# A change to a kernel

A Trainium2 kernel in raw Bass. Each change is traced through the code before it is run; then its result is given, and at the end why.

## The inputs

From the reference program:

~~~python
kernel_name = 'mk_sandwich_d2_jaxref_r8_e1aa6a'
~~~

The reference program's inputs, by name, type and shape:

~~~text
L0_attn_x: float32 [2, 1024, 512]
L0_attn_w_q: float32 [512, 512]
L0_attn_w_k: float32 [512, 512]
L0_attn_w_v: float32 [512, 512]
L0_attn_w_o: float32 [512, 512]
L0_ffn_gate_w: int32 [1376, 512]
L0_ffn_gate_s: float32 [1376, 1]
L0_ffn_up_w: int32 [1376, 512]
L0_ffn_up_s: float32 [1376, 1]
L0_ffn_down_w: int32 [512, 1376]
L0_ffn_down_s: float32 [512, 1]
L1_attn_Wqkv: float32 [512, 544]
L1_attn_Wo: float32 [512, 512]
L1_ffn_W: float32 [512, 512]
L1_ffn_b: float32 [512]
L1_ffn_A: float32 [8, 512, 16]
L1_ffn_B: float32 [8, 16, 512]
L1_ffn_p_scores: float32 [8]
~~~

## The kernel

This version passes the check below. Parts that the changes do not touch are left out, as marked.

~~~python
import itertools
from contextlib import ExitStack
import numpy as np
import concourse.bass as bass
from concourse import mybir
F32 = mybir.dt.float32
F32R = mybir.dt.float32r
BF16 = mybir.dt.bfloat16
I32 = mybir.dt.int32
ALU = mybir.AluOpType
ACT = mybir.ActivationFunctionType
AX = mybir.AxisListType
P = 128
BATCH, SEQ, D = 2, 1024, 512
TOK = BATCH * SEQ
# ... lines 16 to 20 left out
HEADS, HD = 32, 16
GH = 4
NG = HEADS // GH
ITS = BATCH * NG
HALF = 512
KT = SEQ // P
QT = HALF // P
SCALE = HD ** -0.5
# ... lines 29 to 31 left out
LN_EPS = 1e-5
ER = 128
CLAMP, NORM_EPS = 0.5, 1e-6
Q_PARTS = (0, 1, 0)
K_PARTS = (0, 0, 1)
MAIN = HD * len(Q_PARTS)
ALIBI = 4
SHIFT = 2
# ... lines 40 to 45 stand in the diff
        first = kt * P - half * HALF
        if causal and first >= HALF:
            break
# ... lines 49 to 56 stand in the diff
    return pe.matmul(out, left[1], right[0], start=False, stop=stop)
class Norm:
    def __init__(self, sb, ps, sems, tag, buffers=2, blocks=2):
        self.x = sb(f"x{tag}", [P, blocks, TB, D], F32)
        self.xn = sb(f"xn{tag}", [P, TB, D], F32)
        self.high = sb(f"xhT{tag}", [P, buffers, DC, BLK], F32R)
        self.low = sb(f"xlT{tag}", [P, buffers, DC, BLK], F32R)
        self.buffers, self.blocks = buffers, blocks
# ... lines 65 to 67 left out
        self.tp = ps(f"tp{tag}", [P, 2, DC, P], F32)
# ... lines 69 to 71 left out
        self.turned, self.high_out, self.ready = sems("xn_turned"), sems("xhT_ready"), sems("xT_ready")
# ... lines 73 to 75 left out
def load_block(sp, n, x, nb, free=None):
    if nb:
        sp.wait_ge(n.loaded, 16 * nb)
    if free:
        sp.wait_ge(*free)
    sp.dma_start(n.x[:, nb % n.blocks, :, :], x[BLK * nb:BLK * (nb + 1), :].rearrange("(t p) d -> p t d", p=P)
                 ).then_inc(n.loaded, 16)
def norm_stats(dve, n, nb):
# ... lines 84 to 90 left out
    dve.tensor_scalar(n.mv[:, :, 1], n.mv[:, :, 1], LN_EPS, None, ALU.add).then_inc(n.padded, 1)
def norm_apply(dve, n, nb):
# ... lines 93 to 95 left out
    if nb:
        dve.wait_ge(n.turned, TB * nb)
# ... lines 98 to 106 left out
def norm_turn(pe, n, ident, nb, tiles=range(TB)):
    for i in tiles:
# ... lines 109 to 112 left out
        for c in range(DC):
            ins = pe.transpose(n.tp[:, i % 2, c, :], n.xn[:, i, c * P:(c + 1) * P], ident[:, :])
        ins.then_inc(n.turned, 1)
def norm_high(act, n, nb, tiles=range(TB)):
    for i in tiles:
        t = TB * nb + i
        act.wait_ge(n.turned, t + 1)
        act.activation(n.high[:, nb % n.buffers, :, i * P:(i + 1) * P], n.tp[:, i % 2, :, :],
                       ACT.Copy).then_inc(n.high_out, 1)
# ... lines 122 to 128 left out
class Weights:
    def __init__(self, sb, sems, tag, aps):
        self.raw, self.high, self.low, self.order = {}, {}, {}, list(aps)
        self.aps = aps
        self.chunks = {k: ap.shape[0] // P for k, ap in aps.items()}
# ... lines 134 to 142 left out
    def split_high(self, act, keys):
        for k in keys:
            act.wait_ge(self.loaded[k], 16)
            for c in range(self.chunks[k]):
                act.activation(self.high[k][:, c, :], self.raw[k][:, c, :], ACT.Copy).then_inc(self.high_out, 1)
    def split_low(self, dve, keys):
        for k in keys:
            for c in range(self.chunks[k]):
                dve.wait_ge(self.high_out, self.count(k) - self.chunks[k] + c + 1)
# ... lines 152 to 154 left out
        return sum(self.chunks[o] for o in self.order[:self.order.index(k) + 1])
# ... lines 156 to 199 left out
    def __init__(self, sb, sems, tag, buffers=1):
# ... lines 201 to 234 left out
def project(nc, sb, ps, sems, tag, x, ident, w_aps, outputs, constants=(), copies=()):
# ... lines 236 to 238 left out
    ns, nv = len(splits), len(vs)
# ... lines 240 to 243 left out
    vrows = slice(outputs[vs[0]][2], P)
# ... lines 245 to 262 left out
    with nc.Block() as block:
        @block.sync
        def _(sp):
# ... lines 266 to 290 left out
        def _(dve):
            def lows(nb, which):
                for s in which:
# ... lines 294 to 296 left out
                    dve.wait_ge(hi_out, nb * ns + s + 1)
# ... lines 298 to 312 left out
        def _(pool):
# ... lines 314 to 318 left out
        def _(act):
            def copies(nb, us, first):
                for u in us:
# ... lines 322 to 325 left out
                    if turned_v and u == 0:
                        if not first:
                            act.wait_ge(made, nb * n_out)
                        act.activation(vt[vrows, :], acc[vrows, u % 6, :], ACT.Copy).then_inc(vt_out, 1)
                    if u in splits:
                        rows = slice(o[3], o[3] + o[4])
                        act.activation(parts[rows, splits.index(u), 0, :], acc[rows, u % 6, :], ACT.Copy,
                                       scale=o[5]).then_inc(hi_out, 1)
                    elif o[4]:
                        act.activation(vout[:, :, :], acc[:, u % 6, 0:TB * vwide].rearrange(
                            "p (t c) -> p t c", t=TB)[:, :, vwide // 2:], ACT.Copy).then_inc(v_out, 1)
                    else:
                        act.activation(vout[:, vs.index(u), :], acc[:, u % 6, :], ACT.Copy).then_inc(v_out, 1)
# ... lines 339 to 350 left out
        def _(pe):
            def products(nb, us, first):
                for u in us:
# ... lines 354 to 359 left out
                    bank = acc[:, u % 6, :]
                    if turned_v and u == 0 and not first:
                        pe.wait_ge(vt_out, nb)
                    if o[4] and u in vs:
                        pe.wait_ge(vt_out, nb + 1)
                        for t in range(TB):
                            ins = pe.transpose(bank[:, t * vwide:(t + 1) * vwide], vt[vrows, t * P:(t + 1) * P],
                                               ident[vrows, vrows])
                    elif u in splits:
                        for c in range(DC):
                            ins = split_product(pe, bank, w.parts(o[1], c, slice(o[2], o[2] + P)), n.parts(nb, c),
                                                c == 0, c == DC - 1)
                    else:
                        t = vs.index(u)
                        for c in range(DC):
                            ins = split_product(pe, bank, n.parts(nb, c, slice(t * P, (t + 1) * P)),
                                                w.parts(o[1], c, slice(o[2], o[2] + o[3])), c == 0, c == DC - 1)
                    ins.then_inc(made, 1)
            if constants:
                pe.wait_ge(const_loaded, 16 * len(constants))
            norm_turn(pe, n, ident, 0)
            for nb in range(NB):
                pe.wait_ge(n.ready, TB * (nb + 1))
                products(nb, range(0, 4), nb == 0)
# ... lines 384 to 480 stand in the diff
                    for half in range(2):
                        engine.dma_start(qst[dst, buf, half, :, :].bitcast(F32), qparts(a, it, u, half)).then_inc(stacks, 16)
                    engine.dma_start(kst[dst, buf, :, :].bitcast(F32), kparts(b, it, u)).then_inc(stacks, 16)
                if causal:
                    for half in range(2):
                        engine.dma_start(qst[SIDE * u + MAIN:SIDE * u + top, buf, half, :, :].bitcast(F32),
                                         bias_q(it, u, half)).then_inc(stacks, 16)
        @block.sync
# ... lines 489 to 693 stand in the diff
    recip = sb(f"recip{tag}", [P, HEADS], F32)
    on = sb(f"on{tag}", [P, D], F32)
    onh = sb(f"onhT{tag}", [P, 2, DC, P], F32R)
    onl = sb(f"onlT{tag}", [P, 2, DC, P], F32R)
    r = Residual(sb, sems, tag)
    a_ps = ps(f"a_ps{tag}", [P, 2, NG, P], F32)
    b_ps = ps(f"b_ps{tag}", [P, 2, DC, P], F32)
    y_ps = ps(f"y_ps{tag}", [P, 2, D], F32)
    x_loaded, turned, inverted, scaled = sems("x_loaded"), sems("o_turned"), sems("sums_inverted"), sems("o_scaled")
    back, high_out, ready, made = sems("o_turned_back"), sems("ohT_ready"), sems("oT_ready"), sems("y_made")
    with nc.Block() as block:
        @block.sync
        def _(sp):
# ... lines 707 to 723 left out
        def _(pe):
            def turn(t):
                if t >= 2:
                    pe.wait_ge(scaled, t - 1)
                for g in range(NG):
                    ins = pe.transpose(a_ps[:, t % 2, g, :], ot(t // (SEQ // P), g, t % (SEQ // P)), ident[:, :])
                ins.then_inc(turned, 1)
            def turn_back(t):
# ... lines 732 to 734 left out
                for c in range(DC):
                    ins = pe.transpose(b_ps[:, t % 2, c, :], on[:, c * P:(c + 1) * P], ident[:, :])
                ins.then_inc(back, 1)
# ... lines 738 to 740 left out
            for t in range(NT):
# ... lines 742 to 750 left out
                for c in range(DC):
                    ins = split_product(pe, y_ps[:, t % 2, :], (onh[:, t % 2, c, :], onl[:, t % 2, c, :]),
                                        w.parts("wo", c, slice(0, D)), c == 0, c == DC - 1)
                ins.then_inc(made, 1)
        @block.vector
        def _(dve):
            def scale(t):
                dve.wait_ge(turned, t + 1)
# ... lines 759 to 761 left out
                dve.reciprocal(recip[:, :], sums[:, :, HD]).then_inc(inverted, 1)
# ... lines 763 to 789 left out
        def _(act):
# ... lines 791 to 804 left out
        def _(pool):
# ... lines 806 to 809 left out
def gated_ffn(nc, sb, ps, sems, tag, x, x_out, ident, gate_w, gate_s, up_w, up_s, down_w, down_s):
# ... lines 811 to 847 left out
    first, second = (0, 1), (2, 3)
    later = {0: (4, 5), 1: (6, 7), 2: (8,), 3: (9, 10), 4: (11,), 5: (12, 13), 6: (14,), 7: (15, 16), 8: (17,), 9: (18,)}
# ... lines 850 to 858 left out
    with nc.Block() as block:
        @block.sync
        def _(sp):
# ... lines 862 to 961 left out
        def _(pe):
# ... lines 963 to 978 left out
            for nb in range(NB):
                pe.wait_ge(n.ready, TB * (nb + 1))
                for j, k in enumerate(frows):
                    c = nb * FT + j
                    for w, bank, old, made in ((wg, g_ps, silu_out, g_made), (wu, u_ps, h_out, u_made)):
# ... lines 984 to 987 left out
                        for d in range(DC):
                            cols = slice(j * P, j * P + k)
                            ins = split_product(pe, bank[0:k, :], (w[0][:, d, cols], w[1][:, d, cols]),
# ... lines 991 to 999 left out
def adapter_ffn(nc, sb, ps, sems, tag, x, out, ident, w_ap, b_ap, a_ap, bm_ap, p_ap):
# ... lines 1001 to 1003 left out
    scores = sb(f"scores{tag}", [ER, 1], F32)
# ... lines 1005 to 1018 left out
    with nc.Block() as block:
        @block.sync
        def _(sp):
# ... lines 1022 to 1032 left out
        def _(pool):
# ... lines 1034 to 1036 left out
        def _(act):
# ... lines 1038 to 1042 left out
            for nb in range(NB):
# ... lines 1044 to 1055 left out
                for i in range(TB):
# ... lines 1057 to 1065 left out
                    act.activation(m[:, nb % 2, i, :], m_ps[:, t % 2, :], ACT.Copy).then_inc(m_out, 1)
# ... lines 1067 to 1080 left out
        def _(dve):
            def join(nb):
                dve.wait_ge(roots, nb + 1)
                dve.tensor_scalar(gamma[:, 0, :], norms[:, nb % 2, 1, :], NORM_EPS, None, ALU.add).then_inc(g_steps, 1)
# ... lines 1085 to 1092 left out
                for i in range(TB):
                    dve.scalar_tensor_tensor(out=r.tile(nb, i), in0=m[:, nb % 2, i, :], scalar=gamma[:, 2, i:i + 1],
                                             in1=r.tile(nb, i), op0=ALU.mult, op1=ALU.add).then_inc(joined, 1)
# ... lines 1096 to 1102 left out
            for nb in range(NB):
# ... lines 1104 to 1112 left out
                for i in range(TB):
# ... lines 1114 to 1117 left out
                    dve.tensor_tensor(r.tile(nb, i), z_ps[:, t % 2, :], bias[:, :], ALU.add).then_inc(z_out, 1)
# ... lines 1119 to 1130 left out
        def _(pe):
            norm_turn(pe, n, ident, 0)
            for nb in range(NB):
# ... lines 1134 to 1138 left out
                for c in range(DC):
                    ins = split_product(pe, u_ps[:, :], w.parts("a", c, slice(0, ER)), n.parts(nb, c),
                                        c == 0, c == DC - 1)
                ins.then_inc(u_made, 1)
                if nb == 0:
                    pe.wait_ge(w.ready, w.count("bm"))
                for i in range(TB):
# ... lines 1146 to 1149 left out
                    for c in range(DC):
                        ins = split_product(pe, z_ps[:, t % 2, :], n.parts(nb, c, cols),
                                            w.parts("w", c, slice(0, D)), c == 0, c == DC - 1)
                    ins.then_inc(z_made, 1)
                    pe.wait_ge(u_out, nb + 1)
                    if t >= 2:
                        pe.wait_ge(m_out, t - 1)
                    split_product(pe, m_ps[:, t % 2, :], (uh[:, nb % 2, cols], ul[:, nb % 2, cols]),
                                  w.parts("bm", 0, slice(0, D)), True, True).then_inc(m_made, 1)
# ... lines 1159 to 1170 stand in the diff
        bias_copy = nc.dram_tensor("bias_copy", (NG, SIDES, ALIBI, 2, GS * HALF), F32, kind="Internal").ap()
        v_rows = [nc.dram_tensor("v_rows0", (ITS, P, KT, GH * HD), F32, kind="Internal").ap(),
                  nc.dram_tensor("v_rows1", (BATCH, P, KT, HD), F32, kind="Internal").ap()]
        def one(i):
            return slice(i, i + 1) if isinstance(i, int) else bass.ds(i, 1)
        def store_parts(scratch, j):
            def to(nb, s):
# ... lines 1178 to 1191 left out
        def phase():
            ctx, mine = ExitStack(), []
            phases[0] += 1
            number = phases[0]
            def sb(name, shape, dt):
                return ctx.enter_context(nc.sbuf_tensor(name, shape, dt))
            def ps(name, shape, dt):
                return ctx.enter_context(nc.psum_tensor(name, shape, dt))
            def sems(name):
                mine.append(nc.alloc_semaphore(f"{name}_{number}"))
                return mine[-1]
            def give_back():
                nc.clear_and_free_semaphores(mine)
                nc.all_engine_barrier()
            ctx.callback(give_back)
            return ctx, sb, ps, sems
        out0 = [("split", "q", j * P, 0, P, SCALE, store_parts(q_parts[0], j)) for j in range(DC)]
        out0 += [("split", "k", j * P, 0, P, 1.0, store_parts(k_parts[0], j)) for j in range(DC)]
        out0 += [("v", "v", 0, D, False, store_v0) for _ in range(TB)]
        kv = HEADS * HD + 2 * HD - P
# ... lines 1212 to 1218 stand in the diff
            with ctx:
                if layer == 0:
                    project(nc, sb, ps, sems, "A", xs[0], ident, {"q": w_q, "k": w_k, "v": w_v}, out0, consts, copied)
                else:
                    project(nc, sb, ps, sems, "F", xs[2], ident, {"qkv": wqkv}, out1)
            with ExitStack() as kept:
                tag = "BG"[layer]
                oT = kept.enter_context(nc.sbuf_tensor(f"oT{tag}", [P, ITS, 2, HALF], F32))
                def ot(it, half):
                    if isinstance(it, int):
                        return oT[:, it, half, :]
                    return oT[:, bass.ds(it, 1), half, :].rearrange("p a t -> p (a t)")
                def heads_q(c, it, u, half):
                    v = q_parts[layer].rearrange("c i (u j d) (f t) -> c i u f d j t", u=SIDES, d=HD, f=2)
                    return v[c, one(it), u, half].rearrange("i d j t -> (i d) j t")
                def heads_k(c, it, u):
                    if layer:
                        return k_parts[1][c, one(it // NG)].rearrange("b d (j t) -> (b d) j t", j=1)
                    v = k_parts[0].rearrange("c i (u j d) t -> c i u d j t", u=SIDES, d=HD)
                    return v[c, one(it), u].rearrange("i d j t -> (i d) j t")
                def v_of(it):
                    return v_rows[layer][one(it // NG if layer else it)].rearrange("i p k c -> (i p) k c")
                def bias_q(it, u, half):
# ... lines 1242 to 1249 stand in the diff
                with ctx:
                    output(nc, sb, ps, sems, "CH"[layer], xs[2 * layer], xs[2 * layer + 1], ident, o_tile, (w_o, wo1)[layer])
            ctx, sb, ps, sems = phase()
            with ctx:
                if layer == 0:
                    gated_ffn(nc, sb, ps, sems, "D", xs[1], xs[2], ident, gate_w, gate_s, up_w, up_s, down_w, down_s)
# ... lines 1256 to 1262 stand in the diff
    def parts(a):
# ... lines 1264 to 1273 stand in the diff
    q_rows = np.stack(parts(slopes[:, None] * ones) + parts(-slopes[:, None] * pos[None, :]))
# ... lines 1275 to 1282 stand in the diff
    from concourse.bass_utils import run_bass_kernel_spmd as _run
    a = {k: np.asarray(v) for k, v in inputs.items()}
    def columns(v):
        return np.pad(v.reshape(FF), (0, FT * P - FF)).reshape(FT, P).T
    arrays = {
        "x": a["L0_attn_x"].reshape(TOK, D),
        "w_q": a["L0_attn_w_q"].T, "w_k": a["L0_attn_w_k"].T, "w_v": a["L0_attn_w_v"].T, "w_o": a["L0_attn_w_o"].T,
        "gate_w": a["L0_ffn_gate_w"].T, "gate_s": columns(a["L0_ffn_gate_s"]), "up_w": a["L0_ffn_up_w"].T,
        "up_s": columns(a["L0_ffn_up_s"]), "down_w": a["L0_ffn_down_w"].T,
        "down_s": np.broadcast_to(a["L0_ffn_down_s"].reshape(1, D), (P, D)),
        "wqkv": a["L1_attn_Wqkv"], "wo1": a["L1_attn_Wo"], "w1": a["L1_ffn_W"].T,
# ... lines 1294 to 1300 left out
    for name, v in arrays.items():
        v = np.ascontiguousarray(v)
        in_map[f"in_{name}"] = v
        args.append(nc.dram_tensor(f"in_{name}", v.shape, mybir.dt.from_np(v.dtype), kind="ExternalInput").ap())
    args.append(nc.dram_tensor("out_0", (TOK, D), F32, kind="ExternalOutput").ap())
# ... lines 1306 to 1308 left out
~~~

## The check

Each version is built for the chip and then run in the instruction-level simulator with its race detector on. The run must end, and the outputs must be finite and agree with the reference within bounds. A version can fail by a data race, a semaphore race, a deadlock, NaN or inf, wrong values, a read of memory that it has not written, or a refusal by the build. The simulator fills memory that was never written with NaN and refuses most reads of bytes that still belong to an earlier tile.

## Change 1, to the kernel above

~~~diff
--- before.py
+++ after.py
@@ -40,6 +40,10 @@
 SIDE = 64
 SIDES = P // SIDE
 GS = GH // SIDES
+LEAD = 3
+FIXED = 140
+LOWEST = -3.0e38
+JUNK = 8
 def widths(causal, half):
     out = []
     for kt in range(KT):
@@ -49,8 +53,6 @@
         diagonal = causal and first >= 0
         out.append((first if diagonal else 0, diagonal))
     return out
-def settle(engine, passed):
-    engine.sem_inc(passed, 1)
 def split_product(pe, out, left, right, start, stop):
     pe.matmul(out, left[0], right[0], start=start, stop=False)
     pe.matmul(out, left[0], right[1], start=False, stop=False)
@@ -384,97 +386,111 @@
                 if nb < NB - 1:
                     norm_turn(pe, n, ident, nb + 1)
                 products(nb, range(4, n_out), nb == 0)
-def attention(nc, sb, ps, sems, tag, causal, qparts, kparts, vrows, ot, ident, halves, masks, fixed_k, bias_q):
+def attention(nc, sb, ps, sems, tag, causal, qparts, kparts, vrows, ot, ident, ramp, halves, masks, fixed_k, bias_q):
     bias_rows = ALIBI if causal else 0
     top = MAIN + bias_rows
     rows = top + SHIFT
     kh = 1 if causal else GS
     vh = 1 if causal else GH
+    ring, n_st = 4, 3
     qst = sb(f"q_stack{tag}", [P, 3, 2, GS, HALF], F32R)
     kst = sb(f"k_stack{tag}", [P, 3, kh, SEQ], F32R)
     vload = sb(f"v_load{tag}", [P, KT, vh, HD], F32)
-    vone = sb(f"v_ones{tag}", [P, KT, vh, 2 * HD], F32)
-    probs = sb(f"probs{tag}", [P, 16, HALF], F32)
+    vone = sb(f"v_ones{tag}", [P, 2, KT, vh, 2 * HD], F32)
+    probs = sb(f"probs{tag}", [P, ring * GH, HALF], F32)
     maxes = sb(f"maxes{tag}", [P, 2, GH * QT], F32)
+    junk = sb(f"junk{tag}", [P, JUNK, SEQ], BF16) if causal else None
     mrow = sb(f"mrow{tag}", [GH * QT, P], F32)
     mparts = sb(f"mparts{tag}", [GH * QT, SHIFT, P], F32R)
-    s_ps = ps(f"s_ps{tag}", [P, 2, SEQ], F32)
-    st_ps = ps(f"st_ps{tag}", [P, 3, HALF], F32)
+    s_ps = ps(f"s_ps{tag}", [P, 4, HALF], F32)
+    st_ps = ps(f"st_ps{tag}", [P, n_st, HALF], F32)
     o_ps = ps(f"o_ps{tag}", [P, HALF], F32)
     stacks, v_in, v_set, fixed = sems("stacks_loaded"), sems("v_loaded"), sems("v_spread"), sems("fixed_rows")
     scored, maxed = sems("row_scores_ready"), sems("row_max_ready")
     st_made, st_used = sems("key_scores_ready"), sems("key_scores_used")
     m_high, m_parts, m_rows = sems("max_high"), sems("max_parts_ready"), sems("max_rows_ready")
     pv_done, o_out = sems("probs_used"), sems("o_copied")
-    passed, sp_passed = sems("pool_passed"), sems("sp_passed")
     def side(h):
         return SIDE * (h // GS)
-    steps = [(half, kt, *w) for half in range(2) for kt, w in enumerate(widths(causal, half))]
-    n_steps = len(steps)
-    first_of = [next(i for i, s in enumerate(steps) if s[0] == half) for half in range(2)]
+    def key_width(half, qt):
+        return (half * QT + qt + 1) * P if causal else SEQ
+    TURNS = 2 * ITS
+    UNITS = GH * QT
+    steps = [(it, half, kt, *w) for it in range(ITS) for half in range(2) for kt, w in enumerate(widths(causal, half))]
+    first_of = [next(i for i, s in enumerate(steps) if 2 * s[0] + s[1] == t) for t in range(TURNS)] + [len(steps)]
     by_side = [h for j in range(GS) for h in range(j, GH, GS)]
-    row_units = [[(half, qt, h) for qt in range(QT) for h in by_side] for half in range(2)]
-    units_at = [[] for _ in steps]
-    for half in range(2):
-        mine = [i for i, s in enumerate(steps) if s[0] == half]
-        mine = mine[:-1] if causal and half else mine
-        for n, unit in enumerate(row_units[half]):
-            units_at[mine[n * len(mine) // len(row_units[half])]].append((half * GH * QT + n, *unit))
-    turn_at = [f + (0 if causal else 1) for f in first_of]
-    def beside(units):
-        left = [[h for h in range(GH) if side(h) == side(u * GS)] for u in range(SIDES)]
-        out = []
-        for _, _, _, h in units:
-            other = left[1 - h // GS]
-            share = GH // len(units) if len(units) < GH else 1
-            out.append([other.pop(0) for _ in range(min(share, len(other)))])
-        return out, [h for pair in itertools.zip_longest(*left) for h in pair if h is not None]
-    takes = []
-    for i, s in enumerate(steps):
-        heads, rest = beside(units_at[i])
-        takes += [("exp", i, h) for h in [h for hs in heads for h in hs] + rest]
-        if i == turn_at[s[0]]:
-            takes.append(("max", s[0], 0))
-    where = {t: n for n, t in enumerate(takes)}
-    n_takes = len(takes)
-    def is_last(it, k=1):
-        return isinstance(it, int) and it >= ITS - k
-    def bank_of(n):
-        return n % 3
-    skipped = where[("max", 1, 0)]
-    def taken(it, n):
-        return 1 + n_takes * it + n + 1 - (1 if is_last(it) and n >= skipped else 0)
-    def used_before(it, n):
-        m = max(x for x in range(-n_takes, n) if bank_of(x % n_takes) == bank_of(n)
-                and not (is_last(it) and x == skipped))
-        if m < 0:
-            return max(1 + n_takes * it + m + 1, 1) if isinstance(it, int) else 1 + n_takes * it + m + 1
-        return taken(it, m)
-    def last_exp(it, i):
-        return taken(it, max(where[("exp", i, h)] for h in range(GH)))
-    def max_take(n):
-        group, half = n
-        if half == 1:
-            return taken(group, where[("max", 0, 0)])
-        if isinstance(group, int) and group == 0:
-            return 1
-        return taken(group - 1, where[("max", 1, 0)])
-    ring = 4
+    units = [(t, qt, h) for t in range(TURNS) for qt in range(QT) for h in by_side]
+    def plan_units():
+        work = [key_width(t % 2, qt) + FIXED for t, qt, _ in units]
+        done = list(itertools.accumulate(work))
+        group = first_of[2]
+        per_step = done[2 * UNITS - 1] / group
+        ahead = max(done[UNITS * (t + 1) - 1] - per_step * max(first_of[t] - LEAD, 0) for t in range(1, 3))
+        ahead = max(ahead, done[UNITS - 1])
+        at = [[] for _ in steps]
+        before = []
+        for n, d in enumerate(done):
+            i = int(-(-(d - ahead) // per_step)) - 1
+            (before if i < 0 else at[min(i, len(steps) - 1)]).append(n)
+        return before, at
+    before, units_at = plan_units()
+    slot_of, slot_before = [], []
+    holder, at = {}, 0
+    for n, (t, qt, h) in enumerate(units):
+        wide = 2 if key_width(t % 2, qt) > HALF else 1
+        at += at % wide
+        banks = [(at + j) % 4 for j in range(wide)]
+        slot_of.append(banks[0])
+        slot_before.append(max(holder.get(b, -1) for b in banks))
+        holder.update({b: n for b in banks})
+        at += wide
+    def row_parts(t, qt):
+        width = key_width(t % 2, qt)
+        return [(a, min(a + HALF, width)) for a in range(0, width, HALF)]
+    def step_order(i):
+        _, _, _, first, diagonal = steps[i]
+        chunks = [(n, k) for n in units_at[i] for k in range(len(row_parts(*units[n][:2])))]
+        keys = [[], []]
+        for h in range(GH):
+            keys[h // GS] += [("key", h)] + [("mask", h, a) for a in range(2) if diagonal]
+        n_rows, n_keys = max(len(chunks), 1), len(keys[0]) + len(keys[1])
+        out, free = [], [0, 0]
+        while chunks or any(keys):
+            row_side = units[chunks[0][0]][2] // GS if chunks else None
+            u = 0 if free[0] <= free[1] else 1
+            if row_side != u and not keys[u]:
+                u = 1 - u
+            rows_left, keys_left = len(chunks) / n_rows, (len(keys[0]) + len(keys[1])) / n_keys
+            if row_side == u and (rows_left >= keys_left or not keys[u]):
+                n, k = chunks.pop(0)
+                out.append(("row", n, k))
+                a, b = row_parts(*units[n][:2])[k]
+                cost = b - a
+            else:
+                out.append(keys[u].pop(0))
+                cost = HALF - first if out[-1][0] == "key" else SIDE * (out[-1][2] + 1)
+            free[u] = max(free[u], min(free)) + cost
+        return out
+    def heads_of(i):
+        last = ("mask", 1) if steps[i][4] else ("key",)
+        return [item[1] for item in step_order(i) if item[:1] + item[2:] == last]
+    turn_after = {}
+    for t in range(TURNS):
+        i = max([j for j, ns in enumerate(units_at) if any(units[n][0] == t for n in ns)], default=-1)
+        if i >= 0:
+            turn_after[i + 1] = turn_after.get(i + 1, []) + [t]
+    early_turns = [t for t in range(TURNS) if not any(t in ts for ts in turn_after.values())]
+    takes = [("max", t, 0) for t in early_turns]
+    for i in range(len(steps)):
+        takes += [("exp", i, h) for h in heads_of(i)]
+        takes += [("max", t, 0) for t in turn_after.get(i, ())]
+    where = {take: n for n, take in enumerate(takes)}
+    exps_of = [[where["exp", i, h] for h in range(GH)] for i in range(len(steps))]
     n_loads = 16 * SIDES * (3 * len(Q_PARTS) + (2 if causal else 0))
     n_rows = 16 * SHIFT * SIDES
-    loop = range(1, ITS - 3)
-    assert len(loop) % 3 == 0 and n_steps % ring == 0
-    def run(engine, body):
-        body(0, 0, False)
-        with engine.Fori(0, len(loop) // 3) as i:
-            for r in range(3):
-                body(3 * i + 1 + r, (1 + r) % 3, True)
-        for it in range(ITS - 3, ITS):
-            body(it, it % 3, True)
-    def key_width(half, qt):
-        return (half * QT + qt + 1) * P if causal else SEQ
     with nc.Block() as block:
-        def load_stacks(engine, it, buf, sides=range(SIDES)):
+        def load_stacks(engine, it, sides=range(SIDES)):
+            buf = it % 3
             for u in sides:
                 for r, (a, b) in enumerate(zip(Q_PARTS, K_PARTS)):
                     dst = slice(SIDE * u + HD * r, SIDE * u + HD * r + HD)
@@ -489,205 +505,194 @@
         def _(sp):
             def load_v(it):
                 sp.dma_start(vload[:, :, :, :].rearrange("p k h d -> p k (h d)"), vrows(it)).then_inc(v_in, 16)
-            def max_rows(n, half, buf):
-                sp.wait_ge(m_parts, n + 1)
+            def max_rows(t):
+                it, half = divmod(t, 2)
+                sp.wait_ge(m_parts, t + 1)
+                if t:
+                    sp.wait_ge(m_rows, n_rows * t)
                 for p in range(SHIFT):
                     for u in range(SIDES):
                         row = SIDE * u + top + p
-                        sp.dma_start(qst[row:row + 1, buf, half, :, :].rearrange("r h (q c) -> r (h q) c", c=P).bitcast(F32),
+                        sp.dma_start(qst[row:row + 1, it % 3, half, :, :].rearrange("r h (q c) -> r (h q) c", c=P).bitcast(F32),
                                      mparts[GS * QT * u:GS * QT * (u + 1), p, :].bitcast(F32)).then_inc(m_rows, 16)
-            def body(it, buf, before):
-                if before:
-                    sp.wait_ge(st_made, 1 + n_takes * it)
-                max_rows(2 * it + 1, 1, buf)
-                if not is_last(it, 2):
-                    sp.wait_ge(stacks, n_loads * (it + 2))
-                    settle(sp, sp_passed)
-                    load_stacks(sp, it + 2, (buf + 2) % 3)
-                if not is_last(it):
-                    sp.wait_ge(v_set, it + 2)
-                    settle(sp, sp_passed)
-                    load_v(it + 1)
-                if not is_last(it):
-                    max_rows(2 * it + 2, 0, (buf + 1) % 3)
-            load_stacks(sp, 0, 0, range(0, 1))
+            load_stacks(sp, 0, range(0, 1))
             load_v(0)
             sp.wait_ge(stacks, n_loads)
-            load_stacks(sp, 1, 1)
-            max_rows(0, 0, 0)
-            run(sp, body)
-            sp.wait_ge(m_rows, n_rows * 2 * ITS)
+            load_stacks(sp, 1)
+            for it in range(ITS):
+                max_rows(2 * it)
+                if it:
+                    sp.wait_ge(st_made, max(exps_of[first_of[2 * it] - 1]) + 1)
+                if it and it < ITS - 1:
+                    sp.wait_ge(stacks, n_loads * (it + 1))
+                    load_stacks(sp, it + 1)
+                if it < ITS - 1:
+                    sp.wait_ge(v_set, it + 2)
+                    load_v(it + 1)
+                max_rows(2 * it + 1)
+            sp.wait_ge(m_rows, n_rows * TURNS)
         @block.gpsimd
         def _(pool):
-            def spread(it, before):
+            def spread(it):
                 pool.wait_ge(v_in, 16 * (it + 1))
-                if before:
-                    pool.wait_ge(pv_done, n_steps * it)
-                    settle(pool, passed)
-                pool.tensor_copy(vone[:, :, :, 0:HD], vload[:, :, :, :]).then_inc(v_set, 1)
-            def split_max(n, turned):
-                pool.wait_ge(st_used, max_take(turned))
-                settle(pool, passed)
-                pool.wait_ge(m_high, n + 1)
+                if it >= 2:
+                    pool.wait_ge(pv_done, first_of[2 * (it - 1)])
+                pool.tensor_copy(vone[:, it % 2, :, :, 0:HD], vload[:, :, :, :]).then_inc(v_set, 1)
+            def split_max(t):
+                pool.wait_ge(m_high, t + 1)
+                pool.wait_ge(st_used, where["max", t, 0] + 1)
                 pool.tensor_tensor(mparts[:, 1, :], mrow[:, :], mparts[:, 0, :].bitcast(F32),
                                    ALU.subtract).then_inc(m_parts, 1)
-            def body(it, before, last):
-                spread(it, before)
-                split_max(2 * it + 1, (it, 1))
-                if not last:
-                    split_max(2 * it + 2, (it + 1, 0))
             for u in range(SIDES):
                 pool.dma_start(kst[SIDE * u + MAIN:SIDE * u + rows, :, :, :].rearrange("r b h t -> r (b h) t"), fixed_k[
                     ALIBI - bias_rows:, :].rearrange("r (b t) -> r b t", b=1).broadcast_to(
                     [rows - MAIN, 3 * kh, SEQ])).then_inc(fixed, 16)
-            pool.memset(vone[:, :, :, :], 1.0).then_inc(v_set, 1)
+            pool.memset(vone[:, :, :, :, :], 1.0).then_inc(v_set, 1)
             pool.wait_ge(v_set, 1)
-            split_max(0, (0, 0))
-            body(0, False, False)
-            with pool.Fori(1, ITS - 1) as it:
-                body(it, True, False)
-            body(ITS - 1, True, True)
+            spread(0)
+            for t in early_turns:
+                split_max(t)
+            for i, (it, half, kt, *_) in enumerate(steps):
+                for t in turn_after.get(i, ()):
+                    split_max(t)
+                if i - first_of[2 * it] == 1 and it < ITS - 1:
+                    spread(it + 1)
         @block.scalar
         def _(act):
-            def take_max(n, bank):
-                if n is not None:
-                    act.wait_ge(m_rows, n_rows * n)
-                act.activation(mparts[:, 0, :], st_ps[0:GH * QT, bank, 0:P], ACT.Copy, scale=-1.0).then_inc(m_high, 1)
-                act.activation(mrow[:, :], st_ps[0:GH * QT, bank, 0:P], ACT.Copy, scale=-1.0).then_inc(st_used, 1)
-            def body(it, before, last):
-                for n, (kind, i, h) in enumerate(takes):
-                    if kind == "max" and last and i == 1:
-                        continue
-                    act.wait_ge(st_made, taken(it, n))
-                    if kind == "max":
-                        take_max(2 * it + 1 + i, bank_of(n))
-                        continue
-                    first = steps[i][2]
-                    if where[("exp", i, h)] == min(where[("exp", i, o)] for o in range(GH)) and (before or i >= ring):
-                        act.wait_ge(pv_done, n_steps * it + i - ring + 1)
-                    act.activation(probs[:, (i % ring) * GH + h, first:HALF], st_ps[:, bank_of(n), first:HALF],
+            def take_max(t):
+                n = where["max", t, 0]
+                act.wait_ge(st_made, n + 1)
+                if t:
+                    act.wait_ge(m_rows, n_rows * t)
+                turned = st_ps[0:UNITS, n % n_st, 0:P]
+                act.activation(mparts[:, 0, :], turned, ACT.Copy, scale=-1.0).then_inc(m_high, 1)
+                act.activation(mrow[:, :], turned, ACT.Copy, scale=-1.0).then_inc(st_used, 1)
+            def exps(i):
+                first = steps[i][3]
+                order = heads_of(i)
+                for h in order:
+                    n = where["exp", i, h]
+                    act.wait_ge(st_made, n + 1)
+                    if h == order[0] and i >= ring:
+                        act.wait_ge(pv_done, i - ring + 1)
+                    act.activation(probs[:, (i % ring) * GH + h, first:HALF], st_ps[:, n % n_st, first:HALF],
                                    ACT.Exp).then_inc(st_used, 1)
-            load_stacks(act, 0, 0, range(1, SIDES))
-            act.wait_ge(st_made, 1)
-            take_max(None, 2)
-            body(0, False, False)
-            with act.Fori(1, ITS - 1) as it:
-                body(it, True, False)
-            body(ITS - 1, True, True)
+            def copy_o(t):
+                act.wait_ge(pv_done, first_of[t + 1])
+                act.activation(ot(*divmod(t, 2)), o_ps[:, :], ACT.Copy).then_inc(o_out, 1)
+            load_stacks(act, 0, range(1, SIDES))
+            for t in early_turns:
+                take_max(t)
+            for i, (it, half, kt, *_) in enumerate(steps):
+                exps(i)
+                if causal and kt == 0 and i:
+                    copy_o(2 * it + half - 1)
+                for t in turn_after.get(i, ()):
+                    take_max(t)
+            if causal:
+                copy_o(TURNS - 1)
         @block.vector
         def _(dve):
-            def maximum(group, n, half, qt, h):
-                dve.wait_ge(scored, 2 * GH * QT * group + n + 1)
-                dve.reduce_max(maxes[:, half, h * QT + qt:h * QT + qt + 1],
-                               s_ps[:, n % 2, 0:key_width(half, qt)], AX.X).then_inc(maxed, 1)
-            def copy_o(it, half):
-                dve.wait_ge(pv_done, n_steps * it + (first_of[1] if half == 0 else n_steps))
-                dve.tensor_copy(ot(it, half), o_ps[:, :]).then_inc(o_out, 1)
-            def body(it, before, last):
-                for i in range(n_steps):
-                    for n, half, qt, h in units_at[i] if not last else ():
-                        if n == half * GH * QT:
-                            dve.wait_ge(st_made, max_take((it, half)))
-                        maximum(it + 1, n, half, qt, h)
-                    if i == 0 and before:
-                        copy_o(it - 1, 1)
-                    if i == first_of[1]:
-                        copy_o(it, 0)
-            for half in range(2):
-                for n, (_, qt, h) in enumerate(row_units[half]):
-                    maximum(0, half * GH * QT + n, half, qt, h)
-            body(0, False, False)
-            with dve.Fori(1, ITS - 1) as it:
-                body(it, True, False)
-            body(ITS - 1, True, True)
-            copy_o(ITS - 1, 1)
+            def maximum(n):
+                t, qt, h = units[n]
+                width = key_width(t % 2, qt)
+                if n % UNITS == 0 and t >= 2:
+                    dve.wait_ge(st_made, where["max", t - 2, 0] + 1)
+                dve.wait_ge(scored, n + 1)
+                scores = s_ps[:, :, :].rearrange("p b c -> p (b c)")[:, HALF * slot_of[n]:HALF * slot_of[n] + width]
+                out = maxes[:, t % 2, h * QT + qt:h * QT + qt + 1]
+                if causal:
+                    if n >= JUNK and n % (JUNK // 2) == 0:
+                        dve.wait_ge(maxed, n - JUNK // 2)
+                    dve.tensor_tensor_reduce(junk[:, n % JUNK, 0:width], scores, ramp[:, SEQ - width:SEQ], 1.0, LOWEST, ALU.add,
+                                             ALU.max, out).then_inc(maxed, 1)
+                else:
+                    dve.reduce_max(out, scores, AX.X).then_inc(maxed, 1)
+            def copy_o(t):
+                dve.wait_ge(pv_done, first_of[t + 1])
+                dve.tensor_copy(ot(*divmod(t, 2)), o_ps[:, :]).then_inc(o_out, 1)
+            for n in before:
+                maximum(n)
+            for i, (it, half, kt, *_) in enumerate(steps):
+                for n in units_at[i]:
+                    maximum(n)
+                if not causal and kt == 0 and i:
+                    copy_o(2 * it + half - 1)
+            if not causal:
+                copy_o(TURNS - 1)
         @block.tensor
         def _(pe):
-            def masked_out(out, u, which):
-                at = slice(SIDE * u, SIDE * (u + 1))
-                for a in range(2):
-                    lo, hi = (SIDE * a, P) if which == 0 else (0, SIDE * (a + 1))
-                    ins = pe.matmul(out[:, lo:hi], halves[at, a, :], masks[at, which, a, lo:hi],
-                                    start=False, stop=a == 1)
-                return ins
-            def row_parts(half, qt):
-                width = key_width(half, qt)
-                return [(a, min(a + HALF, width)) for a in range(0, width, HALF)]
-            def row_scores(group, buf, n, half, qt, h, part):
-                a, b = row_parts(half, qt)[part]
-                last = b == key_width(half, qt)
-                if part == 0 and not (isinstance(group, int) and group == 0 and n < 2):
-                    pe.wait_ge(maxed, 2 * GH * QT * group + n - 1)
+            def row_scores(n, part):
+                t, qt, h = units[n]
+                it, half = divmod(t, 2)
+                a, b = row_parts(t, qt)[part]
+                if n % (2 * UNITS) == 0 and part == 0:
+                    pe.wait_ge(stacks, n_loads * (it + 1))
+                if part == 0 and slot_before[n] >= 0:
+                    pe.wait_ge(maxed, slot_before[n] + 1)
                 at = slice(side(h), side(h) + top)
-                ins = pe.matmul(s_ps[:, n % 2, a:b], qst[at, buf, half, h % GS, qt * P:(qt + 1) * P],
-                                kst[at, buf, h % kh, a:b], start=True, stop=not (causal and last))
-                if causal and last:
-                    ins = masked_out(s_ps[:, n % 2, b - P:b], h // GS, 0)
-                if last:
+                ins = pe.matmul(s_ps[:, slot_of[n] + part, 0:b - a], qst[at, it % 3, half, h % GS, qt * P:(qt + 1) * P],
+                                kst[at, it % 3, h % kh, a:b], start=True, stop=True)
+                if part == len(row_parts(t, qt)) - 1:
                     ins.then_inc(scored, 1)
-            def key_scores(it, buf, i, h):
-                half, kt, first, diagonal = steps[i]
-                n = where[("exp", i, h)]
-                pe.wait_ge(st_used, used_before(it, n))
-                bank = st_ps[:, bank_of(n), :]
+            def key_scores(i, h):
+                it, half, kt, first, diagonal = steps[i]
+                n = where["exp", i, h]
+                if n >= n_st:
+                    pe.wait_ge(st_used, n - n_st + 1)
                 at = slice(side(h), side(h) + rows)
-                ins = pe.matmul(bank[:, first:HALF], kst[at, buf, h % kh, kt * P:(kt + 1) * P],
-                                qst[at, buf, half, h % GS, first:HALF], start=True, stop=not diagonal)
-                if diagonal:
-                    ins = masked_out(bank[:, first:first + P], h // GS, 1)
-                ins.then_inc(st_made, 1)
-            def turn_max(group, half, bank):
-                pe.wait_ge(maxed, 2 * GH * QT * group + (half + 1) * GH * QT)
-                pe.matmul(st_ps[0:GH * QT, bank, 0:P], maxes[:, half, :], ident[:, :],
+                ins = pe.matmul(st_ps[:, n % n_st, first:HALF], kst[at, it % 3, h % kh, kt * P:(kt + 1) * P],
+                                qst[at, it % 3, half, h % GS, first:HALF], start=True, stop=not diagonal)
+                if not diagonal:
+                    ins.then_inc(st_made, 1)
+            def mask_keys(i, h, a):
+                n, first = where["exp", i, h], steps[i][3]
+                at = slice(side(h), side(h) + SIDE)
+                wide = SIDE * (a + 1)
+                ins = pe.matmul(st_ps[:, n % n_st, first:first + wide], halves[at, a, :], masks[at, a, 0:wide],
+                                start=False, stop=a == 1)
+                if a == 1:
+                    ins.then_inc(st_made, 1)
+            def turn_max(t):
+                n = where["max", t, 0]
+                pe.wait_ge(maxed, UNITS * (t + 1))
+                if n >= n_st:
+                    pe.wait_ge(st_used, n - n_st + 1)
+                pe.matmul(st_ps[0:UNITS, n % n_st, 0:P], maxes[:, t % 2, :], ident[:, :],
                           start=True, stop=True).then_inc(st_made, 1)
-            def values(it, i):
-                half, kt, first, _ = steps[i]
-                if i == 0:
+            def values(i):
+                it, half, kt, first, _ = steps[i]
+                t = 2 * it + half
+                if i == first_of[t] and half == 0:
                     pe.wait_ge(v_set, it + 2)
-                if kt == 0 and not (isinstance(it, int) and it == 0 and half == 0):
-                    pe.wait_ge(o_out, 2 * it + half)
-                last = i == n_steps - 1 or steps[i + 1][0] != half
-                pe.wait_ge(st_used, last_exp(it, i))
+                if kt == 0 and t:
+                    pe.wait_ge(o_out, t)
+                pe.wait_ge(st_used, max(exps_of[i]) + 1)
                 for h in range(GH):
-                    ins = pe.matmul(o_ps[32 * h:32 * h + 32, first:HALF], vone[:, kt, h % vh, :],
-                                    probs[:, (i % ring) * GH + h, first:HALF], start=kt == 0, stop=last)
+                    ins = pe.matmul(o_ps[32 * h:32 * h + 32, first:HALF], vone[:, it % 2, kt, h % vh, :],
+                                    probs[:, (i % ring) * GH + h, first:HALF], start=kt == 0, stop=i + 1 == first_of[t + 1])
                 ins.then_inc(pv_done, 1)
-            def body(it, buf, before):
-                last = is_last(it)
-                if not last:
-                    pe.wait_ge(stacks, n_loads * (it + 2))
-                for i, (half, kt, first, diagonal) in enumerate(steps):
-                    if i == first_of[half]:
-                        pe.wait_ge(m_rows, n_rows * (2 * it + half + 1))
-                    heads, rest = beside(units_at[i])
-                    for unit, hs in zip(units_at[i], heads):
-                        n_parts = len(row_parts(*unit[1:3]))
-                        for k in range(max(n_parts, len(hs))):
-                            if k < n_parts and not last:
-                                row_scores(it + 1, (buf + 1) % 3, *unit, k)
-                            if k < len(hs):
-                                key_scores(it, buf, i, hs[k])
-                    for h in rest:
-                        key_scores(it, buf, i, h)
-                    if i == 0 and before:
-                        values(it - 1, n_steps - 1)
-                    if i > 0:
-                        values(it, i - 1)
-                    if i == turn_at[half] and not (last and half == 1):
-                        n = where[("max", half, 0)]
-                        pe.wait_ge(st_used, used_before(it, n))
-                        turn_max(it + half, 1 - half, bank_of(n))
-            pe.wait_ge(stacks, n_loads)
-            pe.wait_ge(v_set, 1)
             pe.wait_ge(fixed, 16 * SIDES)
-            for half in range(2):
-                for n, (_, qt, h) in enumerate(row_units[half]):
-                    for k in range(len(row_parts(half, qt))):
-                        row_scores(0, 0, half * GH * QT + n, half, qt, h, k)
-                if half == 0:
-                    turn_max(0, 0, 2)
-            run(pe, body)
-            values(ITS - 1, n_steps - 1)
+            for n in before:
+                for part in range(len(row_parts(*units[n][:2]))):
+                    row_scores(n, part)
+            for t in early_turns:
+                turn_max(t)
+            for i, (it, half, kt, *_) in enumerate(steps):
+                if kt == 0:
+                    pe.wait_ge(m_rows, n_rows * (2 * it + half + 1))
+                for kind, *which in step_order(i):
+                    if kind == "row":
+                        row_scores(*which)
+                    elif kind == "key":
+                        key_scores(i, *which)
+                    else:
+                        mask_keys(i, *which)
+                if i:
+                    values(i - 1)
+                for t in turn_after.get(i, ()):
+                    turn_max(t)
+            values(len(steps) - 1)
 def output(nc, sb, ps, sems, tag, x, x_out, ident, ot, wo_ap):
     w = Weights(sb, sems, tag, {"wo": wo_ap})
     xt = sb(f"xt{tag}", [P, 2, TB, D], F32)
@@ -1159,12 +1164,13 @@
                     if i in (1, 2) and nb < NB - 1:
                         norm_turn(pe, n, ident, nb + 1, range(2 * i - 2, 2 * i))
 def build(nc, x, w_q, w_k, w_v, w_o, gate_w, gate_s, up_w, up_s, down_w, down_s, wqkv, wo1, w1, b1, a1, bm1,
-          p1, ident_in, halves_in, masks_in, fixed_k, bias_q_in, out):
+          p1, ident_in, ramp_in, halves_in, masks_in, fixed_k, bias_q_in, out):
     with ExitStack() as whole:
         xs = [x] + [nc.dram_tensor(f"x{k}", (TOK, D), F32, kind="Internal").ap() for k in range(1, 4)] + [out]
         ident = whole.enter_context(nc.sbuf_tensor("ident", [P, P], F32))
+        ramp = whole.enter_context(nc.sbuf_tensor("ramp", [P, SEQ], F32))
         halves = whole.enter_context(nc.sbuf_tensor("halves", [P, 2, P], BF16))
-        masks = whole.enter_context(nc.sbuf_tensor("masks", [P, 2, 2, P], BF16))
+        masks = whole.enter_context(nc.sbuf_tensor("masks", [P, 2, P], BF16))
         q_parts = [nc.dram_tensor(f"q_parts{l}", (2, ITS, GH * HD, SEQ), F32, kind="Internal").ap() for l in range(2)]
         k_parts = [nc.dram_tensor("k_parts0", (2, ITS, GH * HD, SEQ), F32, kind="Internal").ap(),
                    nc.dram_tensor("k_parts1", (2, BATCH, HD, SEQ), F32, kind="Internal").ap()]
@@ -1212,7 +1218,8 @@
         out1 = [("split", "qkv", kv, P - 2 * HD, HD, 1.0, store_k1)]
         out1 += [("split", "qkv", j * P, 0, P, SCALE, store_parts(q_parts[1], j)) for j in range(DC)]
         out1 += [("v", "qkv", P - 2 * HD, 2 * HD, True, store_v1)]
-        consts = [(ident[:, :], ident_in), (halves[:, :, :], halves_in), (masks[:, :, :, :], masks_in)]
+        consts = [(ident[:, :], ident_in), (ramp[:, :], ramp_in), (halves[:, :, :], halves_in),
+                  (masks[:, :, :], masks_in)]
         copied = [(bias_copy.rearrange("g u r f t -> (g u r f) t"), bias_q_in)]
         for layer in range(2):
             ctx, sb, ps, sems = phase()
@@ -1242,8 +1249,8 @@
                     return bias_copy[one(it % NG), u, :, half].rearrange("i r (j t) -> (i r) j t", j=GS)
                 ctx, sb, ps, sems = phase()
                 with ctx:
-                    attention(nc, sb, ps, sems, tag, layer == 1, heads_q, heads_k, v_of, ot, ident, halves,
-                              masks, fixed_k, bias_q)
+                    attention(nc, sb, ps, sems, tag, layer == 1, heads_q, heads_k, v_of, ot, ident, ramp,
+                              halves, masks, fixed_k, bias_q)
                 ctx, sb, ps, sems = phase()
                 def o_tile(b, g, q):
                     return oT[:, b * NG + g, q // QT, (q % QT) * P:(q % QT + 1) * P]
@@ -1256,7 +1263,6 @@
                 else:
                     adapter_ffn(nc, sb, ps, sems, "I", xs[3], xs[4], ident, w1, b1, a1, bm1, p1)
 def shape_constants():
-    bf = np.dtype("bfloat16")
     def rounded(a):
         m, e = np.frexp(a.astype(np.float64))
         return np.ldexp(np.rint(m * 4096) / 4096, e).astype(np.float32)
@@ -1264,10 +1270,13 @@
         high = rounded(a)
         return [high, rounded(a.astype(np.float32) - high)]
     later = np.arange(P)[None, :] > np.arange(P)[:, None]
-    mask_q = np.where(later, np.float32(-1e30), np.float32(0))
+    mask = np.where(later, np.float32(-1e30), np.float32(0))
+    ramp = np.zeros((P, SEQ), np.float32)
+    ramp[:, SEQ - P:] = mask
     row = np.arange(P) % SIDE
     halves = np.stack([np.eye(P)[SIDE * a + row] for a in range(2)], 1)
-    masks = np.stack([np.stack([m[SIDE * a + row] for a in range(2)], 1) for m in (mask_q, mask_q.T)], 1)
+    masks = np.stack([mask.T[SIDE * a + row] for a in range(2)], 1)
+    bf = np.dtype("bfloat16")
     pos = np.arange(SEQ, dtype=np.float32)
     slopes = (2.0 ** (-0.25 * np.arange(1, HEADS + 1, dtype=np.float64))).astype(np.float32)
     ones = np.ones((HEADS, SEQ), np.float32)
@@ -1275,8 +1284,8 @@
     k_rows = np.stack([pos, pos] + [np.ones(SEQ, np.float32)] * (2 + SHIFT))
     bias_q = q_rows.reshape(ALIBI, NG, SIDES, GS, 2, HALF).transpose(1, 2, 0, 4, 3, 5)
     return {
-        "ident": np.eye(P, dtype=np.float32), "halves": halves.astype(bf), "masks": masks.astype(bf),
-        "fixed_k": k_rows, "bias_q": np.ascontiguousarray(bias_q).reshape(-1, GS * HALF),
+        "ident": np.eye(P, dtype=np.float32), "ramp": ramp, "halves": halves.astype(bf),
+        "masks": masks.astype(bf), "fixed_k": k_rows, "bias_q": np.ascontiguousarray(bias_q).reshape(-1, GS * HALF),
     }
 def kernel(**inputs):
     import concourse.bacc as _bacc
~~~

### Trace

1. The hunks, in order.
- Constants `LEAD`, `FIXED`, `LOWEST`, `JUNK` arrive; `settle` leaves.
- `attention` is unrolled: `vone` gets 2 buffers, `junk` is added, `s_ps` becomes 4 single banks, `st_ps` keeps 3 under `n_st`. A static plan (`units_at`, `step_order`, `takes`) replaces the loops.
- SP, Pool, ACT, DVE and PE bodies are rewritten over global step numbers; `passed` and `sp_passed` go.
- The row mask moves from PE to `tensor_tensor_reduce` with `ramp`. The key mask keeps its matmuls, with `masks` now `[P, 2, P]`.
- `build`, `consts`, the attention call and `shape_constants` carry `ramp`.

2. PSUM: `s_ps` is 4 banks, `st_ps` 3, `o_ps` 1, which is 8 of 8. SBUF in the layer-0 attention: `qst` 24576, `kst` 24576, `vload` 2048, `vone` 8192, `probs` 32768, small tiles 1664, `oT` 65536, constants 5632, about 165 KB. Layer 1 drops 12288 of `kst` and much of `vone` and adds 16384 of `junk`, so it is no tighter. Every phase gains 4096 - 512 bytes from `ramp` and `masks`. The totals of other phases are partly left out, but the growth is small.

3. Plan, layer 0. Each unit costs 1164 and a group has 16 steps and 32 units, so 2 units per step. `ahead` is max(32 - 10, 48 - 26) = 22 units. `before` holds units 0..21: all of turn 0 and six of turn 1. Can DVE meet a turn-2 unit inside `before`, which would wait for a `turn_max` that PE issues later? Unit 32 lands at step 5, so no. Turn 1 ends at step 4, its max is turned at step 5, and PE wants its rows at step 8.

4. Plan, layer 1. The halves cost 7360 and 15552; 22912/12 gives 1909.3 per step. `first_of[1]` is 4, so `ahead` is 22912 - 1909.3 = 21002.7; `before` holds units 0..29. Unit 31 lands at step 0, or at 1 if the quotient rounds up, so turn 1 is turned at step 1 or 2, before step 4. Turn 2 ends at step 4 and is turned at 5, before 12. Later groups repeat this. The guard `where["max", t - 2, 0] + 1` is always met by an earlier issue, as every turn's units span several steps.

5. Slots: 1024-wide units take banks 0,1 or 2,3 since `at += at % wide`; narrow ones take one bank. `slot_before` is the latest holder of any bank taken, and part 0 waits `maxed >= slot_before + 1`. DVE reads `HALF * slot ... + width`, inside the four banks. PE never writes a bank that DVE reads.

6. Can the interleaved keys and masks deadlock or share a bank? Take numbers follow the order of each head's last item. `key_scores` waits `st_used >= n - 2`, that is takes up to n - 3. Each side is sequential, so while one head is open only the other side's two heads can finish first, giving n - 1 and n - 2. Take n - 3 was therefore finished earlier in PE order. Open heads differ by at most 2 in n, hence have different banks modulo 3. The popping logic never pops an empty side: when `keys[u]` is empty and the row is on the other side, `u` flips.

7. Masks. For the key side, `mask.T[k][q]` is -1e30 when k > q. Part a=0 covers keys 0..63 over queries 0..63, and a=1 covers keys 64..127 over 0..127; key 63 masks no query past 62, so the shorter width loses nothing. For the row side, `ramp[:, SEQ - width:SEQ]` is zero except its last 128 columns, the diagonal block of that query tile. Values are right.

8. `tensor_tensor_reduce`: one PSUM input, one SBUF input, an fp32 `out` column, a bf16 discard. The PSUM page allows one tensor input from PSUM, so the operands are legal. Whether the builder accepts the positional signature is not shown; the order reads as scale, initial value, two ops, accumulator. `junk` reuse: n=8 waits `maxed >= 4`, n=12 waits 8, so slots 0..3 and 4..7 are free before the rewrite.

9. `maxes[:, t % 2]`: DVE waits for `turn_max(t - 2)` through `st_made`, and `turn_max` waits `maxed >= 16(t + 1)`. `mparts` and `mrow`: ACT waits `m_rows >= 64t`, reached only after SP saw `m_parts >= t`, which follows Pool's read of `mrow`. Pool waits both `m_high` and `st_used`, so both ACT writes are landed. Four DMAs of 16 give 64, matching `n_rows`.

10. Stacks. A load counts 9 or 11 DMAs per side, matching `n_loads`. SP loads group it + 1 into (it + 1) % 3 after `st_made` passes the last key of group it - 1, so readers from it - 2 are finished. PE waits `n_loads * (it + 1)` at the first row unit. Layer 1 reaches that at local step 1 of the preceding group, and SP needs only that earlier end, so no cycle. `max_rows` writes partitions from `top` up, while row scores read below `top`; key readers of that buffer three groups back are covered by the same waits.

11. Values. `memset` makes `v_set` 1, spread k makes k + 2. `spread(it)` from 2 waits `pv_done >= first_of[2 * (it - 1)]`, all readers of buffer it % 2. `load_v(it + 1)` waits for `spread(it)`. Pool's spread at local step 1 needs SP past `max_rows(2 * it)`, whose split came at least two steps before. `load_v` comes before `max_rows(2 * it + 1)` on SP, so there is no cycle there.

12. `probs`: step i waits `pv_done >= i - 3`, i.e. values(i - 4). `o_ps`: `copy_o(t - 1)` waits `pv_done >= first_of[t]`, supplied by `values(i - 1)` in PE's same step; the next turn's first values waits `o_out >= t`. ACT does its exps of step i before that copy, and DVE its maxima, and neither waits on values(i). No cycle. Without the settles, each semaphore is still raised in one engine's order, or by DMAs whose next batch waits for full counts; the two engines loading stack 0 are joined by SP's `n_loads` wait.

13. `ramp` is loaded by `consts` in the first project phase; PE waits `16 * len(constants)` and phases end in a barrier. The dictionary order ident, ramp, halves, masks matches `build`. `bf` is defined before `astype(bf)`.

14. No fault was found. The riskiest access is the discard of `tensor_tensor_reduce`, ordered by `dve.wait_ge(maxed, n - JUNK // 2)`. What remains is acceptance of that instruction by the build, and the unseen space of other phases. The forecast is a pass.

Verdict before the run: it passes the check (chance of passing: 77 in 100).

### Result

The version passed the check. It also gave the right result on a Trainium2 chip.

## Why change 1 passed

A near version failed with a data race:

~~~text
PsumBankConflict: PSUM bank conflict (core 0): Activation READ(st_psG) and the earlier PE WRITE(st_psG) both use PSUM bank 4, partitions 0-31, and nothing orders them: the earlier instruction is PE instruction #6157 and engine Activation is only synchronized with PE instructions through #6156.
Prior Instruction I-19242 :  PE Matmult out=[dt.float32@st_psG_set:[[1536, 128], [1, 128]]] in=[dt.bfloat16@masks_set+16512:[[256, 64], [1, 128]], dt.bfloat16@halves_set+16512:[[256, 64], [1, 128]]] start_tensor_calc=False stop_tensor_calc=True tile_size=(64, 128) tile_position=(64, 0)  update:S[key_scores_ready_6]++1
[cut]
~~~

From that version to this one:

~~~diff
--- before.py
+++ after.py
@@ -472,4 +472,7 @@
             free[u] = max(free[u], min(free)) + cost
         return out
+    def heads_of(i):
+        last = ("mask", 1) if steps[i][4] else ("key",)
+        return [item[1] for item in step_order(i) if item[:1] + item[2:] == last]
     turn_after = {}
     for t in range(TURNS):
@@ -480,5 +483,5 @@
     takes = [("max", t, 0) for t in early_turns]
     for i in range(len(steps)):
-        takes += [("exp", i, item[1]) for item in step_order(i) if item[0] == "key"]
+        takes += [("exp", i, h) for h in heads_of(i)]
         takes += [("max", t, 0) for t in turn_after.get(i, ())]
     where = {take: n for n, take in enumerate(takes)}
@@ -567,5 +570,5 @@
             def exps(i):
                 first = steps[i][3]
-                order = [item[1] for item in step_order(i) if item[0] == "key"]
+                order = heads_of(i)
                 for h in order:
                     n = where["exp", i, h]
~~~

The fragile point is a diagonal step of the causal layer. There a head's scores are finished by its last mask matmul, and the other side's head can finish in between. ACT waits only on a count, `act.wait_ge(st_made, n + 1)`, so take n must be the (n+1)-th increment PE issues. The code itself sets this rule.

`mask_keys` increments at `if a == 1:`, while a step without masks increments at its key matmul. `heads_of` selects exactly those items with `last = ("mask", 1) if steps[i][4] else ("key",)`. Both `takes` and `order` in `exps` use it, so banks, counts and ACT's order agree with PE's increments.

The near version numbered heads by `item[0] == "key"`, the order in which they start. Where a head that started later finished earlier, its increment satisfied the wait for a bank whose last mask was still to come. The message shows this: ACT reads `st_psG` while ordered only through PE #6156, and the conflicting write is PE #6157. That write is a `masks_set` by `halves_set` matmul that ends its group and updates `key_scores_ready_6`. Which two heads swapped is not printed.

The trace in hindsight. The forecast was right. Step 6 decided it: "Take numbers follow the order of each head's last item" is the property that the near version lacked, though the step used it for banks and deadlock and did not tie it to ACT's wait.

Step 4 is false in "every turn's units span several steps": turn 0 is units 0..15, and `before` holds 0..21 in layer 0 and 0..29 in layer 1, so turn 0 spans no step. The guard still holds: in layer 1 unit 32 falls at step 1, after the early turn 0, and unit 48 at step 5, after turn 1's max at step 1 or 2.

The result settles two doubts left open: the positional `tensor_tensor_reduce` signature in step 8, and in step 2 the space of phases whose lines are left out.

To carry over. When a change interleaves several multi-matmul groups that share one counting semaphore, check that the consumer's numbering follows the order of the instructions that carry the increment, and not the order in which the groups start.
